# A change to a kernel

A Trainium2 kernel in raw Bass for eight cores. Each change is traced through the code before it is run; then its result is given, and at the end why.

## The inputs

From the reference program:

~~~python
kernel_name = 'mk_xattn_seq_d4_seqx_r4_e0c585'
~~~

The reference program's inputs, by name, type and shape, before any split over the cores:

~~~text
x: float32 [8, 256, 256]
ctx_1024: float32 [8, 256, 256]
mask_Bx1x1xS2_if1: int32 [8, 1, 1, 256]
mask_Bx1xSxS2_if1: int32 [8, 1, 256, 256]
L0_xattn_sa_wq: float32 [256, 256]
L0_xattn_sa_bq: float32 [256]
L0_xattn_sa_wk: float32 [256, 256]
L0_xattn_sa_bk: float32 [256]
L0_xattn_sa_wv: float32 [256, 256]
L0_xattn_sa_bv: float32 [256]
L0_xattn_sa_wo: float32 [256, 256]
L0_xattn_sa_bo: float32 [256]
L0_xattn_ca_wq: float32 [256, 256]
L0_xattn_ca_bq: float32 [256]
L0_xattn_ca_wk: float32 [256, 256]
L0_xattn_ca_bk: float32 [256]
L0_xattn_ca_wv: float32 [256, 256]
L0_xattn_ca_bv: float32 [256]
L0_xattn_ca_wo: float32 [256, 256]
L0_xattn_ca_bo: float32 [256]
L0_xattn_ffn_w1: float32 [1024, 256]
L0_xattn_ffn_b1: float32 [1024]
L0_xattn_ffn_w2: float32 [256, 1024]
L0_xattn_ffn_b2: float32 [256]
L0_xattn_ln1_g: float32 [256]
L0_xattn_ln1_b: float32 [256]
L0_xattn_ln2_g: float32 [256]
L0_xattn_ln2_b: float32 [256]
L0_xattn_ln3_g: float32 [256]
L0_xattn_ln3_b: float32 [256]
L1_xattn_e_wq: float32 [256, 256]
L1_xattn_e_wk: float32 [256, 256]
L1_xattn_e_wv: float32 [256, 256]
L1_xattn_e_wm: float32 [256, 256]
L1_xattn_e_w1: float32 [256, 512]
L1_xattn_e_w2: float32 [512, 256]
L1_xattn_e_g1: float32 [256]
L1_xattn_e_b1: float32 [256]
L1_xattn_e_g2: float32 [256]
L1_xattn_e_b2: float32 [256]
L1_xattn_d_wq0: float32 [256, 256]
L1_xattn_d_wk0: float32 [256, 256]
L1_xattn_d_wv0: float32 [256, 256]
L1_xattn_d_wm0: float32 [256, 256]
L1_xattn_d_wq1: float32 [256, 256]
L1_xattn_d_wk1: float32 [256, 256]
L1_xattn_d_wv1: float32 [256, 256]
L1_xattn_d_wm1: float32 [256, 256]
L1_xattn_d_w1: float32 [256, 512]
L1_xattn_d_w2: float32 [512, 256]
L1_xattn_d_g0: float32 [256]
L1_xattn_d_b0: float32 [256]
L1_xattn_d_g1: float32 [256]
L1_xattn_d_b1: float32 [256]
L1_xattn_d_g2: float32 [256]
L1_xattn_d_b2: float32 [256]
L2_xattn_sa_ln_g: float32 [256]
L2_xattn_sa_ln_b: float32 [256]
L2_xattn_sa_in_w: float32 [768, 256]
L2_xattn_sa_in_b: float32 [768]
L2_xattn_sa_out_w: float32 [256, 256]
L2_xattn_sa_out_b: float32 [256]
L2_xattn_ca_q_ln_g: float32 [256]
L2_xattn_ca_q_ln_b: float32 [256]
L2_xattn_ca_kv_ln_g: float32 [256]
L2_xattn_ca_kv_ln_b: float32 [256]
L2_xattn_ca_in_w: float32 [768, 256]
L2_xattn_ca_in_b: float32 [768]
L2_xattn_ca_out_w: float32 [256, 256]
L2_xattn_ca_out_b: float32 [256]
L2_xattn_moe_ln_g: float32 [256]
L2_xattn_moe_ln_b: float32 [256]
L2_xattn_router_w: float32 [8, 256]
L2_xattn_router_b: float32 [8]
L2_xattn_e_fc1_w: float32 [8, 1024, 256]
L2_xattn_e_fc1_b: float32 [8, 1024]
L2_xattn_e_fc2_w: float32 [8, 256, 1024]
L2_xattn_e_fc2_b: float32 [8, 256]
L3_xattn_mmha_wq: float32 [256, 256]
L3_xattn_mmha_wq_b: float32 [256]
L3_xattn_mmha_wk: float32 [256, 256]
L3_xattn_mmha_wk_b: float32 [256]
L3_xattn_mmha_wv: float32 [256, 256]
L3_xattn_mmha_wv_b: float32 [256]
L3_xattn_mmha_wo: float32 [256, 256]
L3_xattn_mmha_wo_b: float32 [256]
L3_xattn_mha_wq: float32 [256, 256]
L3_xattn_mha_wq_b: float32 [256]
L3_xattn_mha_wk: float32 [256, 256]
L3_xattn_mha_wk_b: float32 [256]
L3_xattn_mha_wv: float32 [256, 256]
L3_xattn_mha_wv_b: float32 [256]
L3_xattn_mha_wo: float32 [256, 256]
L3_xattn_mha_wo_b: float32 [256]
L3_xattn_ln1_g: float32 [256]
L3_xattn_ln1_b: float32 [256]
L3_xattn_ln2_g: float32 [256]
L3_xattn_ln2_b: float32 [256]
L3_xattn_ln3_g: float32 [256]
L3_xattn_ln3_b: float32 [256]
L3_xattn_ffn_w1: float32 [256, 1024]
L3_xattn_ffn_b1: float32 [1024]
L3_xattn_ffn_w2: float32 [1024, 256]
L3_xattn_ffn_b2: float32 [256]
~~~

## The kernel

This version passes the check below. Parts that the changes do not touch are left out, as marked.

~~~python
from contextlib import ExitStack
import numpy as np
import concourse.bass as bass
from concourse import mybir
F32 = mybir.dt.float32
F32R = mybir.dt.float32r
BF16 = mybir.dt.bfloat16
I32 = mybir.dt.int32
U32 = mybir.dt.uint32
ALU = mybir.AluOpType
ACT = mybir.ActivationFunctionType
AX = mybir.AxisListType
P = 128
B = 8
S = 256
# ... lines 16 to 36 left out
UNITS = ["L0s", "L0c", "L0f1", "L0f2", "L1e", "L1ef", "L1s", "L1c", "L1df", "L2s", "L2c"] + \
# ... lines 38 to 43 left out
ROWS = {"L0s": ["L0_xattn_sa_bv", "L0_xattn_sa_bo", "L0_xattn_ln1_g", "L0_xattn_ln1_b"],
# ... lines 45 to 47 left out
        "L1s": ["L1_xattn_d_g0", "L1_xattn_d_b0"], "L1c": ["L1_xattn_d_g1", "L1_xattn_d_b1"],
# ... lines 49 to 59 left out
        "@L2_xattn_sa_in_b:0", "@L2_xattn_sa_in_b:1", "@L2_xattn_ca_in_b:0", "@L2_xattn_ca_in_b:1",
        "L3_xattn_mmha_wq_b", "L3_xattn_mmha_wk_b", "L3_xattn_mha_wq_b", "L3_xattn_mha_wk_b",
        "L2_xattn_sa_ln_g", "L2_xattn_sa_ln_b", "L2_xattn_ca_q_ln_g", "L2_xattn_ca_q_ln_b",
        "L2_xattn_ca_kv_ln_g", "L2_xattn_ca_kv_ln_b", "L2_xattn_moe_ln_g", "L2_xattn_moe_ln_b",
        "L3_xattn_ln1_g", "L3_xattn_ln1_b", "L3_xattn_ln2_g", "L3_xattn_ln2_b",
        "L3_xattn_ln3_g", "L3_xattn_ln3_b"]
COFF = {}
_o = 0
for _n, _k in [(n, NF) for n in COLS] + [("L0_xattn_ffn_b1", 8), ("L3_xattn_ffn_b1", 8),
                                         ("experts", NE * FE // P), ("router_w", NF * NE), ("router_b", NE),
                                         ("iota", NE), ("key_ones", 1), ("query_ones", 1), ("even", 1), ("odd", 1), ("heads", 2 * 2 * G), ("ident", P),
                                         ("blocks", LB)]:
    COFF[_n] = _o
    _o += _k
NCOLS = _o
WARM = {
    "L0s": dict(front=0, turned=6, rows=0, columns=0, weighted=0, spread=0),
    "L0c": dict(front=4, turned=0, rows=0, columns=0, weighted=0, spread=0),
    "L2s": dict(front=20, turned=0, rows=0, columns=0, weighted=0, spread=0),
    "L2c": dict(front=0, turned=0, rows=0, columns=0, weighted=0, spread=0),
# ... lines 80 to 87 stand in the diff
    "Experts": dict(front=18, turned=4, logits=6),
}
def piece(x):
    return slice(x * PIECE, (x + 1) * PIECE)
class Mark:
    def __init__(self, sem, base):
        self.sem, self.base = sem, base
    def at(self, k):
        return self.sem, self.base + k
class Core:
    def __init__(self, nc, ctx, d):
        self.nc, self.ctx, self.d = nc, ctx, d
        sb = lambda n, s, t=F32: ctx.enter_context(nc.sbuf_tensor(n, s, t))
        def two_kinds(n, s):
            with nc.sbuf_tensor(n, s, F32) as plain:
                pass
            return plain, sb(n + "_r", s, F32R)
        self.sems, self.counts = {}, {}
        self.X = sb("X", [P, NT, D])
        self.C = sb("C", [P, NT, D])
        self.xn = sb("xn", [P, NT, D])
        self.ctx_in = sb("ctx_in", [P, NT, D])
# ... lines 110 to 163 left out
        self.psum = ctx.enter_context(nc.psum_tensor("psum", [P, 8, 512], F32))
# ... lines 165 to 173 left out
    def keep_warm(self, pe, n, bank):
        for _ in range(n):
            pe.matmul(self.psum[:, bank, :], self.ident_bf[:, :], self.still,
                      start=True, stop=True)
# ... lines 178 to 182 left out
    def bank(self, i, a=2):
# ... lines 184 to 191 left out
    def unit_ready(self, name):
        i = UINDEX[name]
        return self.unit_in[i % RING].sem, 16 * (i // RING + 1)
# ... lines 195 to 199 left out
class Turn:
    BANKS = 0, 2
    def __init__(self, c, src, ready, out, ln=None, by_tile=True, takes=1):
        self.c, self.src, self.ready, self.out, self.ln = c, src, ready, out, ln
        self.behind = [NT - 1 - t if by_tile else 0 for t in range(NT)]
        self.turned = c.mark("turned", NF)
        self.taken_a = c.mark("turn_taken_act", takes)
        self.taken_v = c.mark("turn_taken_dve", takes)
    def tensor(self, pe):
        c = self.c
        ready, last = self.ready
        pe.wait_ge(*self.taken_a.at(0))
        pe.wait_ge(*self.taken_v.at(0))
        for t in range(NT):
            pe.wait_ge(ready, last - self.behind[t])
            for f in range(NF):
                m = pe.transpose(c.psum[:, self.BANKS[f], t * P:(t + 1) * P], self.src[:, t, f * P:(f + 1) * P], c.ident)
                if t == NT - 1:
                    m.then_inc(self.turned.sem, 1)
    def scalar(self, a):
        c = self.c
        a.wait_ge(*self.turned.at(1))
# ... lines 222 to 226 left out
    def vector(self, v):
        c = self.c
        v.wait_ge(*self.turned.at(2))
# ... lines 230 to 237 left out
class SplitTurn(Turn):
    def __init__(self, c, src, ready, ln=None):
        super().__init__(c, src, ready, c.xT, ln, takes=1 if ln else 0)
        self.hi_a, self.hi_v = c.mark("turn_hi_act", 1 if ln else NF), c.mark("turn_hi_dve", 1 if ln else 0)
        self.lo = c.mark("turn_lo", NF)
    def scalar(self, a):
        c = self.c
        if self.ln:
            a.wait_ge(*self.turned.at(1))
            gain = dict(bias=c.col(self.ln[1], 0), scale=c.col(self.ln[0], 0))
# ... lines 248 to 250 left out
        for f in range(NF):
            a.wait_ge(*self.turned.at(f + 1))
            a.activation(c.xh[:, f, :], c.half(self.BANKS[f]), ACT.Copy).then_inc(self.hi_a.sem, 1)
    def vector(self, v):
        c = self.c
        if self.ln:
            v.wait_ge(*self.turned.at(NF))
# ... lines 258 to 291 left out
class Norm:
    def __init__(self, c, src, ready):
        self.c, self.src, self.from_ = c, src, ready
        self.r = Rstd(c)
        self.normed = c.mark("normed", NT)
        self.ready = self.normed.at(NT)
# ... lines 298 to 304 left out
    def apply(self, v):
        c = self.c
        v.wait_ge(*self.r.rstd.at(1))
        for t in range(NT):
            v.tensor_scalar(c.xn[:, t, :], self.src[:, t, :], c.mv[:, t, 0:1], c.rstd[:, t:t + 1],
# ... lines 310 to 313 left out
class Finish:
    def __init__(self, c, kind, layer, state, state_ready, bias, g):
# ... lines 316 to 319 left out
        self.ready = self.x_done.at(NT)
# ... lines 321 to 324 left out
    def gpsimd(self, pool):
        c = self.c
        row = self.bias if self.kind != "inner" else self.g + 1
        pool.wait_ge(*c.rows_ready(self.layer))
        pool.wait_ge(*self.from_)
        pool.wait_ge(*self.x_done.at(0))
        pool.tensor_tensor(c.xb[:, :, :], self.state[:, :, :],
                           c.row(self.layer, row).unsqueeze(1).broadcast_to([P, NT, D]), ALU.add
                           ).then_inc(self.xb.sem, 1)
# ... lines 334 to 376 left out
class Attention:
# ... lines 378 to 383 left out
    def __init__(self, c, name, state_ready, bq, bk, kind, g, mask=None, ln=None, kvT=None, kv_ready=None, by_tile=True):
        self.c, self.name, self.bq, self.bk, self.mask = c, name, bq, bk, mask
        self.cross = kvT is not None
# ... lines 387 to 389 left out
        self.norm = Norm(c, c.X, state_ready) if ln else None
        self.turn = Turn(c, c.xn if ln else c.X, self.norm.ready if ln else state_ready, c.xT, ln, by_tile)
# ... lines 392 to 412 left out
        self.fin = Finish(c, kind, name, c.X, state_ready, 1, g)
        self.ready = self.fin.ready
        c.unit_done[name] = self.fin.out_psum.at(NT)
        self.fill = None
        self.start = None
        self.next = None
# ... lines 419 to 423 left out
    def step(self, engine):
        if self.fill:
            next(self.fill[engine])
    def k_proj(self, pe, f):
        project_features(self.c, pe, self.c.half(self.K_BANK[f]), self.c.unit(self.name), NF * D, D, f, self.kvT
                         ).then_inc(self.k_psum.sem, 1)
# ... lines 430 to 432 left out
    def v_proj(self, pe, t):
        c = self.c
        w, out = c.unit(self.name), c.bank(self.V_BANK)
        for k in range(NF):
            a = 2 * NF * D + k * D
            m = pe.matmul(out[:, t, :], self.kvT[:, k, t * P:(t + 1) * P], w[:, a:a + D], start=k == 0, stop=k == NF - 1)
        if t == NT - 1:
            m.then_inc(self.v_psum.sem, 1)
    def own_values(self, pe, t):
        self.keys_there(pe, 1, 1)
        pe.wait_ge(*self.c.unit_ready(self.name))
        if self.fill:
            pe.wait_ge(*self.values_bank)
        self.v_proj(pe, t)
# ... lines 447 to 573 left out
    def values(self, pe, b, k):
# ... lines 575 to 582 left out
        if self.fill and b == self.BLOCKS // 2 and k == 0:
# ... lines 584 to 615 left out
    def product(self, pe, f):
# ... lines 617 to 619 left out
        for t in range(NT):
# ... lines 621 to 623 left out
            if f == NF - 1:
                m.then_inc(self.fin.out_psum.sem, 1)
# ... lines 626 to 634 left out
    def context_keys(self, pe, f):
        pe.wait_ge(*self.c.unit_ready(self.name))
        pe.wait_ge(*self.kv_ready)
        self.k_proj(pe, f)
    def front(self, pe):
        c = self.c
        warm = WARM[self.name]
        if self.cross:
            self.context_keys(pe, 1)
            for t in range(NT):
                self.v_proj(pe, t)
            self.stack_k(pe, 0)
        c.keep_warm(pe, warm["front"], self.GUARD_BANK)
# ... lines 648 to 652 left out
        c.keep_warm(pe, warm["turned"], self.GUARD_BANK)
        if self.start:
# ... lines 655 to 659 left out
            for f in range(NF):
                self.k_proj(pe, f)
# ... lines 662 to 665 left out
            self.start.turn_context(pe)
        else:
            pe.wait_ge(*c.unit_ready(self.name))
            self.turn.done(pe)
            for f in range(NF):
                self.q_proj(pe, f)
                if not self.cross:
                    self.k_proj(pe, f)
# ... lines 674 to 677 left out
        if self.start:
            for mark in self.start.ready:
# ... lines 680 to 687 left out
        c.keep_warm(pe, warm["rows"], self.GUARD_BANK)
        self.score_rows(pe, 4)
        self.score_rows(pe, 5)
    def middle_self(self, pe):
# ... lines 692 to 694 left out
        if self.fill:
# ... lines 696 to 704 left out
        if self.fill:
# ... lines 706 to 712 left out
        if self.fill:
# ... lines 714 to 738 left out
    def middle_cross(self, pe):
# ... lines 740 to 743 left out
        if self.fill:
# ... lines 745 to 747 left out
        else:
            self.c.keep_warm(pe, WARM[self.name]["columns"], 5)
# ... lines 750 to 783 left out
    def tensor(self, pe):
        c = self.c
        warm = WARM[self.name]
        self.front(pe)
# ... lines 788 to 802 left out
        c.keep_warm(pe, warm["weighted"], 5)
        self.sums(pe, 1, 1)
        self.product(pe, 0)
        self.spread_reciprocals(pe, 1)
        if self.next:
            self.next.context_keys(pe, 0)
        else:
            c.keep_warm(pe, warm["spread"], 5)
        self.product(pe, 1)
# ... lines 812 to 847 left out
    def scalar(self, a):
# ... lines 849 to 851 left out
        if self.norm:
            self.norm.scalar(a)
# ... lines 854 to 860 left out
        if self.start:
# ... lines 862 to 865 left out
            self.start.take_context(a)
# ... lines 867 to 883 left out
        for b in range(self.BLOCKS):
            if b >= 2:
                a.wait_ge(*self.pv.at(b - 1))
            for n in range(self.UNITS):
# ... lines 888 to 890 left out
                bias = dict(bias=c.key_bias[:, k:k + 1]) if self.mask == "keys" else {}
# ... lines 892 to 900 left out
        if self.next:
            self.next.k_split(a, 0)
        self.fin.scalar(a)
# ... lines 904 to 994 left out
    def vector(self, v):
        c = self.c
        if self.norm:
            self.norm.find(v)
            if self.cross:
                self.k_rest(v, 0)
            self.norm.apply(v)
# ... lines 1002 to 1047 left out
        if self.next and not self.next.norm:
            self.next.k_rest(v, 0)
        self.fin.vector(v)
    def gpsimd(self, pool):
        c = self.c
        if self.start:
            self.start.double_context(pool)
        pool.wait_ge(*self.maxed.at(1))
        self.fin.gpsimd(pool)
        self.step("gpsimd")
        if self.start:
            self.start.set_keys(pool)
        for layer, *which in self.ahead:
            layer.split_ahead(pool, *which)
    def sync(self, sp):
        pass
def three_pass(pe, out, lh, ll, rh, rl, first, last):
    pe.matmul(out, lh, rh, start=first, stop=False)
    pe.matmul(out, lh, rl, start=False, stop=False)
    return pe.matmul(out, ll, rh, start=False, stop=last)
class FeedForward:
    BANKS = (1, 3, 4, 5, 6, 7)
    def __init__(self, c, name, units, hi_slots, hidden, state, state_ready, b1, kind, bias, g, ln=None, full=None):
        self.full = c.hid if full is None else full
        self.hid_hi, self.hid_lo = c.tile(0), c.tile(3)
        self.banks = len(self.BANKS)
# ... lines 1074 to 1080 stand in the diff
        self.n = hidden // P
        self.w_hi, self.w_lo = c.mark("ffn_weights_hi", PIECES * len(units)), c.mark("ffn_weights_lo", PIECES * len(units))
        self.hid_psum = c.mark("hidden_psum", self.n)
        self.hi, self.lo = c.mark("hidden_hi", self.n), c.mark("hidden_lo", self.n)
        self.full_a, self.full_v = c.mark("hidden_act", self.n // 2), c.mark("hidden_dve", self.n // 2)
        self.fin = Finish(c, kind, name, state, state_ready, bias, g)
        self.ready = self.fin.ready
        c.unit_done[units[0]] = self.hid_psum.at(self.n)
        c.unit_done[units[-1]] = self.fin.out_psum.at(NT)
    def weights(self, m):
        i = UINDEX[self.units[m]] % RING
        return self.c.hi[self.hi_slots[m]], self.c.ring_lo[i]
    def split_ahead(self, pool, m):
        c = self.c
        w = c.unit(self.units[m])
        hi, lo = self.weights(m)
        pool.wait_ge(*c.unit_ready(self.units[m]))
        if self.place_left:
            pool.wait_ge(*self.place_left[m])
        for x in range(PIECES):
# ... lines 1101 to 1106 left out
    def taken(self, j):
        return (self.full_a, self.full_v)[j % 2].at(j // 2 + 1)
    def tensor(self, pe):
        c, n = self.c, self.n
        if self.fill:
            next(self.fill["tensor"])
        c.keep_warm(pe, WARM[self.name]["front"], self.BANKS[0])
        self.turn.tensor(pe)
        if self.beside:
            self.beside.turn(pe)
        c.keep_warm(pe, WARM[self.name]["turned"], self.BANKS[0])
        pe.wait_ge(*self.w_lo.at(PIECES))
        self.turn.hi_done(pe)
        wh, wl = self.weights(0)
        for j in range(n):
            if j >= self.banks:
                pe.wait_ge(*self.taken(j - self.banks))
            out = c.half(self.BANKS[j % self.banks])
            columns = [slice(k * self.hidden + j * P, k * self.hidden + (j + 1) * P) for k in range(NF)]
            for k in range(NF):
                pe.matmul(out, wh[:, columns[k]], c.xh[:, k, :], start=k == 0, stop=False)
                pe.matmul(out, wl[:, columns[k]], c.xh[:, k, :], start=False, stop=False)
            if j == 0:
                self.turn.done(pe)
# ... lines 1131 to 1145 stand in the diff
                q = slice(t * P, (t + 1) * P)
                m = three_pass(pe, c.half(2 * t), self.hid_hi[:, j, q], self.hid_lo[:, j, q], wh[:, a:a + D], wl[:, a:a + D],
                               j == 0, j == n - 1)
                if j == n - 1:
                    m.then_inc(self.fin.out_psum.sem, 1)
    def scalar(self, a):
        c = self.c
        if self.norm:
            self.norm.scalar(a)
        if self.fill:
            next(self.fill["scalar"])
        self.turn.scalar(a)
        if self.beside:
            self.beside.take(a)
        for j in range(self.n):
            a.wait_ge(*self.hid_psum.at(j + 1))
            bias = dict(bias=c.col(self.b1, j)) if self.b1 else {}
            src = c.half(self.BANKS[j % self.banks])
# ... lines 1164 to 1173 stand in the diff
        if self.norm:
            self.norm.vector(v)
        self.turn.vector(v)
        for j in range(self.n):
            if j % 2:
                v.wait_ge(*self.hi.at(j + 1))
                src = c.half(self.BANKS[j % self.banks])
                if self.b1:
                    i = v.tensor_scalar(self.full[:, j, :], src, c.col(self.b1, j), 0.0, ALU.add, ALU.max)
                else:
                    i = v.tensor_scalar(self.full[:, j, :], src, 0.0, None, ALU.max)
                i.then_inc(self.full_v.sem, 1)
# ... lines 1186 to 1193 stand in the diff
        if self.fill:
            next(self.fill["gpsimd"])
    def sync(self, sp):
        pass
class LinearAttention:
    Q, K, V, KV, MSG = (1, 2), 3, 4, 5, 6
    TURNED = 1, 3
# ... lines 1201 to 1212 stand in the diff
        self.k_psum, self.k_ex, self.k_rl, self.ke = mk(kv + "k_psum", 1), mk(kv + "k_exp", 1), mk(kv + "k_relu", 1), mk(kv + "k", 1)
        self.v_psum, self.vo, self.kv_psum, self.bd = mk(kv + "v_psum", 1), mk(kv + "v", 1), mk(kv + "kv_psum", 1), mk(kv + "blocks", 1)
        self.msg_psum, self.den, self.rcp, self.ms = mk("lin_msg_psum", 1), mk("lin_den", 1), mk("lin_rcp", 1), mk("lin_msg", NT)
        self.msg_turned, self.mt_a, self.mt_v = mk("lin_turned", NF), mk("lin_turned_act", 1), mk("lin_turned_dve", 1)
        self.fin = Finish(c, "inner", name, state, state_ready, None, g)
        self.ready = self.fin.ready
        c.unit_done[name] = self.fin.out_psum.at(NT)
        part = lambda i: c.hid[:, 2 * i:2 * i + 2, :]
        self.t_ex, self.t_rl, self.t_kex, self.t_krl = part(0), part(1), part(2), part(3)
        self.qT, self.kt, self.mT, self.vo_sb, self.bd_sb, self.kvT = c.rcp, c.on, c.y, c.vo, c.bd, c.xT
        if self.cross:
            self.t_kex, self.t_krl = c.pv_sb[:, 0, :, :], c.pv_sb[:, 1, :, :]
            self.kt, self.vo_sb, self.kvT = c.picked, c.vo_ctx, c.cT
            self.bd_sb = c.pv_sb[:, 0, :, :].rearrange("p i s -> p (i s)")[:, 0:NF * LB].rearrange("p (f n) -> p f n", f=NF)
        self.KVP = c.psum[:, self.KV, 0:NF * LB].rearrange("p (f n) -> p f n", f=NF)
        self.MSP = c.psum[:, self.MSG:self.MSG + NT, 0:NF * LB].rearrange("p t (f n) -> p t f n", f=NF)
    def k_proj(self, pe):
        project_tokens(self.c, pe, self.c.bank(self.K), self.c.unit(self.name), NF * D, self.kvT).then_inc(self.k_psum.sem, 1)
    def v_proj(self, pe):
        project_tokens(self.c, pe, self.c.bank(self.V), self.c.unit(self.name), 2 * NF * D, self.kvT).then_inc(self.v_psum.sem, 1)
    def kv(self, pe):
        pe.wait_ge(*self.ke.at(1))
        pe.wait_ge(*self.vo.at(1))
        for f in range(NF):
            for t in range(NT):
                m = pe.matmul(self.KVP[:, f, :], self.kt[:, t, f * P:(f + 1) * P], self.vo_sb[:, t, f, :], start=t == 0, stop=t == NT - 1)
        m.then_inc(self.kv_psum.sem, 1)
    def turn_context(self, pe):
        c = self.c
        pe.wait_ge(*self.context_ready)
        for f in range(NF):
            for t in range(NT):
                m = pe.transpose(c.bank(self.C_TURN)[:, f, t * P:(t + 1) * P], self.context[:, t, f * P:(f + 1) * P], c.ident)
        m.then_inc(self.c_turned.sem, 1)
    def take_context(self, a):
        a.wait_ge(*self.c_turned.at(1))
        a.activation(self.kvT[:, :, :], self.c.bank(self.C_TURN), ACT.Copy).then_inc(self.c_taken.sem, 1)
# ... lines 1250 to 1263 stand in the diff
            self.k_proj(pe)
            self.v_proj(pe)
        for f in range(NF):
            project_features(c, pe, c.half(self.Q[f]), w, 0, D, f, c.xT).then_inc(self.q_psum.sem, 1)
# ... lines 1268 to 1281 stand in the diff
            for t in range(NT):
                m = pe.transpose(c.psum[:, self.TURNED[f], t * P:(t + 1) * P], c.z[:, t, f * P:(f + 1) * P], c.ident)
            m.then_inc(self.msg_turned.sem, 1)
        c.keep_warm(pe, WARM[self.name]["product"], self.MSG)
        for f in range(NF):
            pe.wait_ge(*(self.mt_a, self.mt_v)[f].at(1))
            for t in range(NT):
                a = 3 * NF * D + f * D
                m = pe.matmul(c.half(2 * t), self.mT[:, f, t * P:(t + 1) * P], w[:, a:a + D], start=f == 0, stop=f == NF - 1,
                              skip_group_check=True)
                if f == NF - 1:
                    m.then_inc(self.fin.out_psum.sem, 1)
    def k_parts(self, a):
        k = self.c.bank(self.K)
        a.wait_ge(*self.k_psum.at(1))
        a.activation(self.t_kex, k, ACT.Exp).then_inc(self.k_ex.sem, 1)
        a.activation(self.t_krl, k, ACT.Relu).then_inc(self.k_rl.sem, 1)
    def take_values(self, a):
        a.wait_ge(*self.v_psum.at(1))
# ... lines 1301 to 1311 stand in the diff
        for f in range(NF):
# ... lines 1313 to 1324 stand in the diff
            v.scalar_tensor_tensor(self.kt[:, :, :], self.t_kex, 1.0, self.t_krl, ALU.min, ALU.add).then_inc(self.ke.sem, 1)
        for f in range(NF):
            v.wait_ge(*self.q_ex.at(f + 1))
            v.wait_ge(*self.q_rl.at(f + 1))
# ... lines 1329 to 1336 stand in the diff
        v.reciprocal(c.lrcp[:, :, :, :], c.lden[:, :, :, :]).then_inc(self.rcp.sem, 1)
        v.wait_ge(*self.rcp.at(1))
        for t in range(NT):
            v.tensor_tensor(c.z[:, t, :].rearrange("p (f j d) -> p f j d", f=NF, d=LD),
                            self.MSP[:, t, :, 0:P].rearrange("p f (j d) -> p f j d", d=LD),
                            c.lrcp[:, t, :, :].unsqueeze(3).broadcast_to([P, NF, P // LD, LD]), ALU.mult
                            ).then_inc(self.ms.sem, 1)
        v.wait_ge(*self.msg_turned.at(2))
        v.tensor_copy(self.mT[:, 1, :], c.half(self.TURNED[1])).then_inc(self.mt_v.sem, 1)
        self.fin.vector(v)
    def heads_apart(self, v):
        c = self.c
        v.wait_ge(*self.kv_psum.at(1))
        blocks = c.cols[:, COFF["blocks"]:COFF["blocks"] + LB]
        v.tensor_tensor(self.bd_sb[:, :, :], self.KVP, blocks.unsqueeze(1).broadcast_to([P, NF, LB]), ALU.mult).then_inc(self.bd.sem, 1)
    def put_keys_together(self, pool):
        pool.wait_ge(*self.k_ex.at(1))
        pool.tensor_scalar(self.kt[:, :, :], self.t_kex, 1.0, None, ALU.min).then_inc(self.k_min.sem, 1)
        pool.wait_ge(*self.k_min.at(1))
# ... lines 1356 to 1364 stand in the diff
    BANK = 7
    def __init__(self, c, context_ready):
        self.c = c
        self.place_left = None
        self.bank_left = None
        self.norm = Norm(c, c.ctx_in, context_ready)
        self.turned, self.taken = c.mark("normed_context_turned", 1), c.mark("normed_context_taken", NF)
        self.ready = self.taken.at(NF)
    def turn(self, pe):
        c = self.c
        pe.wait_ge(*self.norm.ready)
        pe.wait_ge(*self.bank_left)
        for f in range(NF):
            for t in range(NT):
                m = pe.transpose(c.bank(self.BANK)[:, f, t * P:(t + 1) * P], c.xn[:, t, f * P:(f + 1) * P], c.ident)
        m.then_inc(self.turned.sem, 1)
    def take(self, a):
        c = self.c
        a.wait_ge(*self.turned.at(1))
        for f in range(NF):
            a.activation(c.ctxnT[:, f, :], c.bank(self.BANK)[:, f, :], ACT.Identity, bias=c.col("L2_xattn_ca_kv_ln_b", f),
                         scale=c.col("L2_xattn_ca_kv_ln_g", f)).then_inc(self.taken.sem, 1)
    def apply(self, v):
        v.wait_ge(*self.place_left)
        self.norm.apply(v)
class ContextLayers:
    BANK = 7
    HIDDEN = 7, 6
    STEPS = 13
    def __init__(self, c, state_ready):
        self.c, self.from_ = c, state_ready
        mk = lambda name, k: c.mark("context_" + name, k)
        self.psum, self.taken = mk("psum", self.STEPS), mk("taken", self.STEPS)
        self.exp, self.keys, self.queries = mk("exp", 2), mk("keys", 2), mk("queries", 2)
        self.den, self.rcp, self.message = mk("den", NT), mk("reciprocal", NT), mk("message", NT)
        self.stats, self.mv = mk("ln_stats", 2 * NT), mk("ln_mv", 2 * NT)
        self.log, self.rstd = mk("ln_log", 2), mk("ln_rstd", 2)
        self.xb, self.scaled, self.done = mk("plus_bias", 2), mk("scaled", 2 * NT), mk("done", 2 * NT)
        self.ready = self.done.at(2 * NT)
        self.bank = c.bank(self.BANK)
        self.norm = None
# ... lines 1406 to 1412 stand in the diff
            for t in range(NT):
                m = pe.transpose(self.bank[:, f, t * P:(t + 1) * P], src[:, t, f * P:(f + 1) * P], self.c.ident)
        m.then_inc(self.psum.sem, 1)
    def tensor(self, pe):
        c = self.c
        w, w1 = c.unit("L1e"), c.unit("L1ef")
        blocks = self.bank.rearrange("p a n -> p (a n)")[:, 0:NF * LB].rearrange("p (f n) -> p f n", f=NF)
        pe.wait_ge(*self.from_)
        self.turn(pe, c.C, 1)
        yield
        pe.wait_ge(*c.unit_ready("L1e"))
        pe.wait_ge(*self.taken.at(1))
        project_tokens(c, pe, self.bank, w, NF * D, c.cT).then_inc(self.psum.sem, 1)
        yield
        pe.wait_ge(*self.taken.at(2))
        project_tokens(c, pe, self.bank, w, 2 * NF * D, c.cT).then_inc(self.psum.sem, 1)
        yield
        pe.wait_ge(*self.taken.at(3))
        for f in range(NF):
# ... lines 1432 to 1434 left out
        pe.wait_ge(*self.taken.at(4))
# ... lines 1436 to 1441 left out
        pe.wait_ge(*self.queries.at(2))
        for t in range(NT):
            pe.wait_ge(*self.taken.at(5 + t))
# ... lines 1445 to 1448 left out
        pe.wait_ge(*self.taken.at(7))
        self.turn(pe, c.xn, 8)
        yield
        pe.wait_ge(*self.taken.at(8))
# ... lines 1453 to 1462 left out
        pe.wait_ge(*self.taken.at(9))
# ... lines 1464 to 1467 left out
        pe.wait_ge(*c.unit_ready("L1ef"))
        hidden = 4 * P
        pe.wait_ge(*self.taken.at(10))
# ... lines 1471 to 1475 left out
        pe.wait_ge(*self.taken.at(12))
        pe.wait_ge(*self.norm.ready)
# ... lines 1478 to 1483 left out
    def take(self, a, out, n, func=ACT.Copy):
        a.wait_ge(*self.psum.at(n))
        a.activation(out, self.bank, func).then_inc(self.taken.sem, 1)
    def scalar(self, a):
# ... lines 1488 to 1495 left out
        a.activation(c.vo[:, :, :, 0:P], self.bank.rearrange("p t (f n) -> p t f n", f=NF), ACT.Copy).then_inc(self.taken.sem, 1)
# ... lines 1497 to 1515 left out
        self.norm.norm.scalar(a)
        yield
        yield
        for j in range(2):
            a.wait_ge(*self.psum.at(11 + j))
            a.activation(c.hid[:, 2 * j:2 * j + 2, :], c.bank(self.HIDDEN[j]), ACT.Relu).then_inc(self.taken.sem, 1)
# ... lines 1522 to 1531 left out
    def vector(self, v):
# ... lines 1533 to 1536 left out
        psum = self.bank.rearrange("p a n -> p (a n)")[:, 0:NF * LB].rearrange("p (f n) -> p f n", f=NF)
        blocks = c.cols[:, COFF["blocks"]:COFF["blocks"] + LB]
        v.tensor_tensor(c.bd[:, :, :], psum, blocks.unsqueeze(1).broadcast_to([P, NF, LB]), ALU.mult).then_inc(self.taken.sem, 1)
        yield
        for t in range(NT):
# ... lines 1542 to 1546 left out
            v.tensor_tensor(c.xn[:, t, :].rearrange("p (f j d) -> p f j d", f=NF, d=LD),
                            psum[:, :, 0:P].rearrange("p f (j d) -> p f j d", d=LD),
                            c.lrcp[:, t, :, :].unsqueeze(3).broadcast_to([P, NF, P // LD, LD]), ALU.mult
                            ).then_inc(self.taken.sem, 1)
# ... lines 1551 to 1558 left out
        self.norm.norm.find(v)
        yield
        self.norm.apply(v)
# ... lines 1562 to 1566 left out
    def moments(self, v, i):
        c = self.c
        v.wait_ge(*self.taken.at((9, 13)[i]))
# ... lines 1570 to 1574 left out
    def end(self, v, i):
# ... lines 1576 to 1578 left out
        v.wait_ge(*c.rows_ready(layer))
        for t in range(NT):
            v.scalar_tensor_tensor(self.y[i][:, t, :], self.y[i][:, t, :], c.ctx_mv[:, t, 0:1], c.row(layer, 0),
                                   ALU.subtract, ALU.mult).then_inc(self.scaled.sem, 1)
        v.wait_ge(*self.scaled.at(NT * (i + 1)))
        v.wait_ge(*self.rstd.at(i + 1))
        v.wait_ge(*self.xb.at(i + 1))
        for t in range(NT):
            v.scalar_tensor_tensor(c.C[:, t, :], self.y[i][:, t, :], c.ctx_rstd[:, t:t + 1], self.plus[i][:, t, :],
                                   ALU.mult, ALU.add).then_inc(self.done.sem, 1)
    def gpsimd(self, pool):
        for i, (out, mark) in enumerate(((self.kt, self.keys), (self.qT, self.queries))):
            pool.wait_ge(*self.exp.at(i + 1))
            pool.wait_ge(*self.taken.at(2 * i + 2))
            pool.tensor_scalar(out, self.exps, 1.0, None, ALU.min).then_inc(mark.sem, 1)
            pool.wait_ge(*mark.at(1))
            pool.tensor_tensor(out, out, self.relus, ALU.add).then_inc(mark.sem, 1)
        yield
        c = self.c
        for i, layer in enumerate(("L1e", "L1ef")):
# ... lines 1599 to 1604 stand in the diff
                               ).then_inc(self.xb.sem, 1)
            yield
class Experts:
    NB = FE // P // 2
    BANKS = (3, 4, 5, 1)
    LAST_OUT = 0, 2
    OUT = 6
    AHEAD = HI_SLOTS // 2
    def __init__(self, c, state_ready, ln):
        self.c = c
        self.norm = Norm(c, c.X, state_ready)
        self.turn = Turn(c, c.xn, self.norm.ready, c.hT, ln)
        mk = c.mark
        self.x_hi, self.x_lo = mk("moe_x_hi", 1), mk("moe_x_lo", 1)
        self.lg_psum, self.step, self.top = mk("logits_psum", 1), mk("gate_step", 10), mk("gate_top", 2 * NT)
        self.gate_exp, self.gate_turned, self.gateT = mk("gate_exp", 1), mk("gate_turned", 1), mk("gate_rows", 1)
        self.bias_psum = mk("expert_bias_psum", 1)
        n = NE * self.NB
        self.hid_psum, self.gelu = mk("expert_hidden_psum", n), mk("gelu", 2 * n)
        self.hid_hi, self.hid_lo = mk("expert_hidden_hi", n), mk("expert_hidden_lo", n)
# ... lines 1625 to 1627 left out
        self.ready = self.mixed.at(NT * (NE + 1))
# ... lines 1629 to 1648 left out
    def make_hi(self, eng, copy, e, m):
# ... lines 1650 to 1652 left out
        eng.wait_ge(*c.unit_ready(f"E{e}{m + 1}"))
        eng.wait_ge(*self.place_left(e, m))
        copy(hi[:, :], w[:, :]).then_inc(self.hi_done[m][who].sem, 1)
    def make_lo(self, eng, e, m, at=slice(0, UNIT)):
# ... lines 1657 to 1659 left out
        eng.wait_ge(*self.c.unit_ready(f"E{e}{m + 1}"))
        eng.tensor_tensor(lo[:, at], w[:, at], hi[:, at].bitcast(F32), ALU.subtract).then_inc(self.lo_done[m][who].sem, 1)
    def split_ahead(self, pool, e, m):
        who_hi, n_hi, who_lo, n_lo = self.plan[e, m]
        w, lo, hi = self.unit(e, m)
        pool.wait_ge(*self.c.unit_ready(f"E{e}{m + 1}"))
# ... lines 1666 to 1709 left out
    def tensor(self, pe):
        c = self.c
        c.keep_warm(pe, WARM["Experts"]["front"], self.OUT)
        self.turn.tensor(pe)
        c.keep_warm(pe, WARM["Experts"]["turned"], self.OUT)
# ... lines 1715 to 1721 left out
        c.keep_warm(pe, WARM["Experts"]["logits"], self.OUT)
# ... lines 1723 to 1739 left out
    def scalar(self, a):
        c = self.c
        self.norm.scalar(a)
# ... lines 1743 to 1775 left out
    def vector(self, v):
        c = self.c
        self.norm.vector(v)
# ... lines 1779 to 1830 left out
    def gpsimd(self, pool):
        for e in range(self.AHEAD, NE):
            for m in range(2):
                if self.plan[e, m][2] == "pool":
                    for x in range(PIECES):
                        self.make_lo(pool, e, m, piece(x))
        pool.wait_ge(self.lo_done[1]["pool"].sem, self.plan[NE - 1, 1][3])
        pool.wait_ge(*self.out.at(NE - 1))
        for x in range(PIECES):
            pool.memset(self.c.other_half(0)[:, piece(x)], 0.0).then_inc(self.zeros.sem, 1)
        pool.wait_ge(*self.zeros.at(PIECES))
    def sync(self, sp):
        pass
def program(nc, d):
    with ExitStack() as ctx:
# ... lines 1846 to 1868 left out
        first_in = [c.mark(f"first_{n}_in", 16) for n in ("queries", "keys")]
        x_in, cols_in, ctx_in = c.mark("x_in", 16), c.mark("cols_in", 16), c.mark("context_in", 16)
# ... lines 1871 to 1886 left out
        def load_rows(sp, i):
            name = RLAYERS[i]
            if i >= ROW_SLOTS:
                sp.wait_ge(*layers[RLAYERS[i - ROW_SLOTS]].ready)
# ... lines 1891 to 1894 left out
        class Start:
            def sync(self, sp):
# ... lines 1897 to 1903 left out
                sp.dma_start(c.ctx_in[:, :, :], d["ctx"]).then_inc(ctx_in.sem, 16)
# ... lines 1905 to 1915 left out
            def tensor(self, pe):
                pe.wait_ge(*set_up.at(1))
                for _ in range(WARM["start"]):
# ... lines 1919 to 1928 left out
            def gpsimd(self, pool):
                pool.memset(c.sel[:, :, :, :].bitcast(F32), 0.0).then_inc(sel_zero.sem, 1)
                pool.wait_ge(*sel_zero.at(1))
                for i in range(2):
                    pool.memset(c.other_half(i), 0.0).then_inc(zeros.sem, 1)
                    pool.wait_ge(*zeros.at(i + 1))
                pool.memset(c.vx[:, :, :, :, :], 1.0).then_inc(zeros.sem, 1)
                for i in range(2):
                    pool.memset(c.negb[i][:, :, :, :], 0.0).then_inc(zeros.sem, 1)
                for vo in (c.vo, c.vo_ctx):
                    pool.memset(vo[:, :, :, P:LB], 1.0).then_inc(zeros.sem, 1)
                pool.dma_start(causal[0], d["causal_q"]).then_inc(causal_in.sem, 16)
                pool.dma_start(causal[1], d["causal_k"]).then_inc(causal_in.sem, 16)
                pool.dma_start(c.b2[:, :], d["b2"]).then_inc(c.b2_in.sem, 16)
# ... lines 1943 to 1956 left out
            def turn_context(self, pe):
                pe.wait_ge(*ctx_in.at(16))
                for f in range(NF):
                    for t in range(NT):
                        m = pe.transpose(c.bank(1)[:, f, t * P:(t + 1) * P], c.ctx_in[:, t, f * P:(f + 1) * P], c.ident)
                m.then_inc(ctx_turned.sem, 1)
            def take_context(self, a):
                a.wait_ge(*ctx_turned.at(1))
                a.activation(c.ctxT[:, :, :], c.bank(1), ACT.Copy).then_inc(ctx_taken.sem, 1)
            def double_context(self, pool):
                pool.wait_ge(*ctx_in.at(16))
                pool.tensor_tensor(c.C[:, :, :], c.ctx_in[:, :, :], c.ctx_in[:, :, :], ALU.add).then_inc(doubled.sem, 1)
# ... lines 1969 to 1977 left out
        l0s = add(Attention(c, "L0s", x_in.at(16), "L0_xattn_sa_bq", "L0_xattn_sa_bk", "post", 2, mask="self", by_tile=False))
        ctxn = ContextNorm(c, ctx_taken.at(1))
        l0c = add(Attention(c, "L0c", l0s.ready, "L0_xattn_ca_bq", "L0_xattn_ca_bk", "post", 2, mask="keys",
                            kvT=c.ctxT, kv_ready=ctx_taken.at(1)))
        l0s.next, l0s.start = l0c, start
        start.first_ready = [m.at(16) for m in first_in]
        start.cast = ident_set.at(1)
        start.selected = [m.at(3) for m in sel_set]
        start.ready = (mask_set.at(1), zeros.at(7), ctx_taken.at(1))
        start.columns_ready = mask_set.at(2)
        context = ContextLayers(c, doubled.at(1))
        l0f = add(FeedForward(c, "L0f", ("L0f1", "L0f2"), (0, 1), 1024, c.X, l0c.ready, "L0_xattn_ffn_b1", "post", 0, 1, full=c.hid_l0))
        fill = dict.fromkeys(("tensor", "scalar", "vector", "gpsimd"))
        l0s.fill_left, l0c.fill_left = context.taken.at(7), context.taken.at(10)
        l0s.values_bank = context.taken.at(2)
        l0s.fill = l0c.fill = l0f.fill = fill
        l0f.banks -= 1
        context.norm = l0f.beside = ctxn
        ctxn.place_left = context.taken.at(8)
# ... lines 1997 to 2003 stand in the diff
        l2c = add(Attention(c, "L2c", l2s.ready, "@L2_xattn_ca_in_b:0", "@L2_xattn_ca_in_b:1", "pre", 0,
                            ln=ln("L2_xattn_ca_q_ln"), kvT=c.ctxnT, kv_ready=ctxn.ready))
        l2s.next = l2c
        moe = add(Experts(c, l2c.ready, ln("L2_xattn_moe_ln")))
        l3s = add(Attention(c, "L3s", moe.ready, "L3_xattn_mmha_wq_b", "L3_xattn_mmha_wk_b", "pre", 0, mask="causal",
                            ln=ln("L3_xattn_ln1")))
        l3c = add(Attention(c, "L3c", l3s.ready, "L3_xattn_mha_wq_b", "L3_xattn_mha_wk_b", "pre", 0,
                            ln=ln("L3_xattn_ln2"), kvT=c.ctxT, kv_ready=ctx_taken.at(1)))
        l3s.next = l3c
        l3s.zeros = moe.zeros.at(PIECES)
        l3f = add(FeedForward(c, "L3f", ("L3f1", "L3f2"), (0, 1), 1024, c.X, l3c.ready, "L3_xattn_ffn_b1", "pre", 0, 0,
                              ln=ln("L3_xattn_ln3")))
        stored = c.mark("stored", 16 * NT)
        l0s.ahead = [(l0f, 0), (l0f, 1)]
        l2s.ahead = [(moe, 0, 0), (moe, 0, 1)]
        l2c.ahead = [(moe, 1, 0), (moe, 1, 1)]
        l3s.ahead = [(l3f, 0), (l3f, 1)]
        l3f.place_left = [moe.out.at(NE - 1)] * 2
        layers.update({"L0s": l0s, "L0c": l0c, "L0f": l0f, "L1e": context, "L1ef": context, "L1s": l1s, "L1c": l1c,
                       "L1df": l1df, "L2s": l2s, "L2c": l2c, "L3s": l3s, "L3c": l3c, "L3f": l3f})
        with nc.Block() as block:
            @block.sync
            def _(sp):
# ... lines 2027 to 2043 left out
                for t in range(NT):
                    sp.wait_ge(*l3f.fin.x_done.at(t + 1))
# ... lines 2046 to 2048 left out
            def _(pe):
                fill["tensor"] = context.tensor(pe)
# ... lines 2051 to 2055 left out
            def _(a):
                fill["scalar"] = context.scalar(a)
# ... lines 2058 to 2060 left out
            def _(v):
                fill["vector"] = context.vector(v)
# ... lines 2063 to 2065 left out
            def _(pool):
                fill["gpsimd"] = context.gpsimd(pool)
                for s in stages:
                    s.gpsimd(pool)
                    if s is l1s:
# ... lines 2071 to 2142 left out
~~~

## The check

Each version is built for the chip and then run in the instruction-level simulator with its race detector on. The run must end, and the outputs must be finite and agree with the reference within bounds. A version can fail by a data race, a semaphore race, a deadlock, NaN or inf, wrong values, a read of memory that it has not written, or a refusal by the build. The simulator fills memory that was never written with NaN and refuses most reads of bytes that still belong to an earlier tile. The race detector takes semaphore waits and drains, with what follows from them, as order. Queue order serves between TensorE's matmuls and transposes, except in the row-tile case below; on another engine it does not order a compute instruction's write after an earlier compute instruction's read, whatever the distance. It also counts as data races, when nothing orders them, two engines on one PSUM bank and 32-partition quadrant, reads included; two matmuls from different row tiles of one tiling mode into one bank and quadrant; and two Pool instructions in which different Q7 cores both read or both write the same 16 partitions, the cores being counted from each operand's start partition. A wait on an engine's compute instruction covers its earlier compute instructions. Most reads of SBUF or PSUM bytes last written under another tensor's name are refused, padding included.

## Change 1, to the kernel above

~~~diff
--- before.py
+++ after.py
@@ -80,8 +80,8 @@
     "L3s": dict(front=12, turned=0, rows=0, columns=0, weighted=0, spread=0),
     "L3c": dict(front=0, turned=0, rows=0, columns=0, weighted=0, spread=0),
     "L0f": dict(front=1, turned=1),
-    "L1s": dict(front=3, turned=2, queries=2, message=6, product=1),
-    "L1c": dict(front=11, turned=3, queries=6, message=6, product=1),
+    "L1s": dict(front=1, turned=2, queries=1, message=1, product=1),
+    "L1c": dict(front=3, turned=3, queries=6, message=6, product=1),
     "L1df": dict(front=12, turned=3),
     "L3f": dict(front=14, turned=4),
     "start": 7,
@@ -1074,7 +1074,6 @@
         self.place_left = None
         self.fill = None
         self.beside = None
-        self.after = None
         self.c, self.name, self.units, self.hi_slots, self.hidden, self.b1 = c, name, units, hi_slots, hidden, b1
         self.norm = Norm(c, state, state_ready) if ln else None
         self.turn = SplitTurn(c, c.xn if ln else state, self.norm.ready if ln else state_ready, ln)
@@ -1131,15 +1130,11 @@
             for k in range(NF):
                 m = pe.matmul(out, wh[:, columns[k]], c.xl[:, k, :], start=False, stop=k == NF - 1)
             m.then_inc(self.hid_psum.sem, 1)
-        if self.fill:
-            next(self.fill["tensor"])
         one = len(self.units) == 1
         pe.wait_ge(*self.w_lo.at(PIECES * len(self.units)))
         wh, wl = self.weights(len(self.units) - 1)
         off = NF * self.hidden if one else 0
         for j in range(n):
-            if self.after and j == n - 1:
-                self.after.turn_context(pe)
             pe.wait_ge(*self.lo.at(j + 1))
             a = off + j * D
             for t in range(NT):
@@ -1164,10 +1159,6 @@
             a.activation(self.hid_hi[:, j, :], src, ACT.Relu, **bias).then_inc(self.hi.sem, 1)
             if j % 2 == 0:
                 a.activation(self.full[:, j, :], src, ACT.Relu, **bias).then_inc(self.full_a.sem, 1)
-        if self.fill:
-            next(self.fill["scalar"])
-        if self.after:
-            self.after.take_context(a)
         self.fin.scalar(a)
     def vector(self, v):
         c = self.c
@@ -1186,8 +1177,6 @@
             v.wait_ge(*self.taken(j))
             v.tensor_tensor(self.hid_lo[:, j, :], self.full[:, j, :], self.hid_hi[:, j, :].bitcast(F32), ALU.subtract
                             ).then_inc(self.lo.sem, 1)
-        if self.fill:
-            next(self.fill["vector"])
         self.fin.vector(v)
     def gpsimd(self, pool):
         self.fin.gpsimd(pool)
@@ -1201,12 +1190,13 @@
     def __init__(self, c, name, state, state_ready, g, context=None, context_ready=None):
         self.c, self.name = c, name
         self.next = None
+        self.fill = self.bank_left = None
         self.turn = Turn(c, state, state_ready, c.xT)
         self.cross = context is not None
         mk = c.mark
         if self.cross:
             self.context, self.context_ready = context, context_ready
-            self.C_TURN, self.K, self.V, self.KV = 7, 6, 5, 4
+            self.C_TURN, self.K, self.V, self.KV = 0, 4, 5, 3
             self.c_turned, self.c_taken, self.k_min = mk("lin_context_turned", 1), mk("lin_context_taken", 1), mk("lin_k_min", 1)
         self.q_psum, self.q_ex, self.q_rl, self.qe = (mk("lin_" + n, NF) for n in ("q_psum", "q_exp", "q_relu", "q"))
         kv = "lin_context_" if self.cross else "lin_"
@@ -1250,14 +1240,14 @@
     def tensor(self, pe):
         c = self.c
         w = c.unit(self.name)
-        if self.next:
-            pe.wait_ge(*c.unit_ready(self.next.name))
-            pe.wait_ge(*self.next.c_taken.at(1))
-            self.next.k_proj(pe)
-            self.next.v_proj(pe)
-        c.keep_warm(pe, WARM[self.name]["front"], self.MSG + 1)
+        if self.fill:
+            next(self.fill["tensor"])
+        if self.cross:
+            self.v_proj(pe)
+            self.kv(pe)
+        c.keep_warm(pe, WARM[self.name]["front"], self.MSG)
         self.turn.tensor(pe)
-        c.keep_warm(pe, WARM[self.name]["turned"], self.MSG + 1)
+        c.keep_warm(pe, WARM[self.name]["turned"], self.MSG)
         pe.wait_ge(*c.unit_ready(self.name))
         self.turn.done(pe)
         if not self.cross:
@@ -1268,14 +1258,20 @@
         if not self.cross:
             self.kv(pe)
         if self.next:
-            self.next.kv(pe)
+            self.next.turn_context(pe)
         c.keep_warm(pe, WARM[self.name]["queries"], self.MSG)
         pe.wait_ge(*self.qe.at(NF))
         pe.wait_ge(*self.bd.at(1))
+        if self.fill:
+            pe.wait_ge(*self.bank_left)
         for t in range(NT):
             for f in range(NF):
                 m = pe.matmul(self.MSP[:, t, f, :], self.qT[:, f, t * P:(t + 1) * P], self.bd_sb[:, f, :], start=True, stop=True)
         m.then_inc(self.msg_psum.sem, 1)
+        if self.next:
+            pe.wait_ge(*c.unit_ready(self.next.name))
+            pe.wait_ge(*self.next.c_taken.at(1))
+            self.next.k_proj(pe)
         c.keep_warm(pe, WARM[self.name]["message"], self.TURNED[0])
         pe.wait_ge(*self.ms.at(NT))
         for f in range(NF):
@@ -1301,11 +1297,11 @@
         a.activation(self.vo_sb[:, :, :, 0:P], self.c.bank(self.V).rearrange("p t (f n) -> p t f n", f=NF), ACT.Copy).then_inc(self.vo.sem, 1)
     def scalar(self, a):
         c = self.c
-        if self.next:
-            self.next.k_parts(a)
+        if self.cross:
+            self.take_values(a)
         self.turn.scalar(a)
-        if self.next:
-            self.next.take_values(a)
+        if self.fill:
+            next(self.fill["scalar"])
         if not self.cross:
             self.k_parts(a)
             self.take_values(a)
@@ -1313,12 +1309,20 @@
             a.wait_ge(*self.q_psum.at(f + 1))
             a.activation(self.t_ex[:, f, :], c.half(self.Q[f]), ACT.Exp).then_inc(self.q_ex.sem, 1)
             a.activation(self.t_rl[:, f, :], c.half(self.Q[f]), ACT.Relu).then_inc(self.q_rl.sem, 1)
+        if self.next:
+            self.next.take_context(a)
         a.wait_ge(*self.msg_turned.at(1))
         a.activation(self.mT[:, 0, :], c.half(self.TURNED[0]), ACT.Copy).then_inc(self.mt_a.sem, 1)
+        if self.next:
+            self.next.k_parts(a)
         self.fin.scalar(a)
     def vector(self, v):
         c = self.c
         self.turn.vector(v)
+        if self.fill:
+            next(self.fill["vector"])
+        if self.cross:
+            self.heads_apart(v)
         if not self.cross:
             v.wait_ge(*self.k_ex.at(1))
             v.wait_ge(*self.k_rl.at(1))
@@ -1329,8 +1333,6 @@
             v.scalar_tensor_tensor(self.qT[:, f, :], self.t_ex[:, f, :], 1.0, self.t_rl[:, f, :], ALU.min, ALU.add).then_inc(self.qe.sem, 1)
         if not self.cross:
             self.heads_apart(v)
-        if self.next:
-            self.next.heads_apart(v)
         v.wait_ge(*self.msg_psum.at(1))
         v.tensor_scalar(c.lden[:, :, :, :], self.MSP[:, :, :, P:LB], 1e-6, None, ALU.add).then_inc(self.den.sem, 1)
         v.wait_ge(*self.den.at(1))
@@ -1356,9 +1358,9 @@
         pool.wait_ge(*self.k_rl.at(1))
         pool.tensor_tensor(self.kt[:, :, :], self.kt[:, :, :], self.t_krl, ALU.add).then_inc(self.ke.sem, 1)
     def gpsimd(self, pool):
+        self.fin.gpsimd(pool)
         if self.next:
             self.next.put_keys_together(pool)
-        self.fin.gpsimd(pool)
     def sync(self, sp):
         pass
 class ContextNorm:
@@ -1406,7 +1408,7 @@
         slot = [c.hid[:, 2 * i:2 * i + 2, :] for i in range(4)]
         self.exps, self.relus, self.kt, self.qT = slot
         self.mT = slot[0]
-        self.y, self.plus = (slot[1], slot[2]), (slot[2], slot[3])
+        self.y, self.plus = (slot[1], c.xn[:, :, :]), (slot[2], c.ctx_in[:, :, :])
         c.unit_done["L1e"], c.unit_done["L1ef"] = self.psum.at(9), self.psum.at(13)
     def turn(self, pe, src, n):
         for f in range(NF):
@@ -1599,6 +1601,7 @@
             pool.wait_ge(*c.rows_ready(layer))
             if i:
                 pool.wait_ge(*self.done.at(NT))
+                pool.wait_ge(*self.norm.norm.ready)
             else:
                 pool.wait_ge(*self.taken.at(5))
             pool.tensor_tensor(self.plus[i], c.C[:, :, :], c.row(layer, 1).unsqueeze(1).broadcast_to([P, NT, D]), ALU.add
@@ -1997,7 +2000,8 @@
         ctxn.bank_left = context.taken.at(11)
         l1s = add(LinearAttention(c, "L1s", c.X, l0f.ready, 0))
         l1c = add(LinearAttention(c, "L1c", c.X, l1s.ready, 0, context=c.C, context_ready=context.ready))
-        l1s.next = l0f.after = l1c
+        l1s.next = l1c
+        l1s.fill, l1s.bank_left = fill, context.taken.at(context.STEPS)
         l1df = add(FeedForward(c, "L1df", ("L1df",), (3,), 512, c.X, l1c.ready, None, "inner", None, 0))
         l2s = add(Attention(c, "L2s", l1df.ready, "@L2_xattn_sa_in_b:0", "@L2_xattn_sa_in_b:1", "pre", 0,
                             ln=ln("L2_xattn_sa_ln")))
~~~

### Trace

1. The hunks in order.
- WARM: fewer warming matmuls in L1s and L1c.
- FeedForward: `after` goes, and one `next(self.fill[...])` goes from each of tensor, scalar and vector.
- LinearAttention init: `fill` and `bank_left` are added; for L1c the banks become C_TURN 0, K 4, V 5, KV 3.
- tensor: the fill step comes first; L1c's v_proj and kv move into L1c; warming moves to bank 6; turn_context (bank 0) and k_proj (bank 4) of L1c run inside L1s; `bank_left` is waited before bank 7.
- scalar and vector: the fill comes after the turn; take_context, k_parts, take_values and heads_apart move.
- gpsimd: `fin` comes before put_keys_together.
- ContextLayers: `y[1]` becomes `c.xn`, `plus[1]` becomes `c.ctx_in`, and the pool gets a wait on `norm.norm.ready`.
- program: L1s gets `fill` and `context.taken.at(13)`.

2. Generator counts. L0f's tensor and scalar each called `next` twice and its vector once. Now tensor and scalar call once in L0f and once in L1s, and vector once in L1s. Pool keeps its call in L0f. Each engine makes the same number of calls, so no extra StopIteration arises. The last tensor segment holds `pe.wait_ge(*self.taken.at(12))` and `self.norm.ready`. The latter needs `beside.turn`, which follows L0f's first `next`, so it is the segment that moved.

3. Can the moved segments deadlock? PE in L1s emits context product 13, then turns X (needs L0f.ready). Scalar does turn.scalar, then the fill (psum 13, statistics). Vector does turn.vector (`turned.at(2)`), then moments, end(1). None of these needs a later PE instruction. End(1) waits xb 2, which the pool gives in L0f after `done.at(NT)` and `normed.at(NT)`; both come from vector steps before L0f's removed one, since L0f's beside.turn already needs the norm. PE then waits `context_ready`, done 4, in `turn_context`, and vector gets there before its q work. Scalar's own chain is fill, k_parts, q loop, and only then take_context. PE has issued q_proj, v_proj and kv before turn_context, and kv needs ke (vector) and vo (scalar), both after the fill and both needing only PE work issued before kv. No cycle.

4. Do ring or row loads close a cycle? L1ef's slot is freed at psum 13, now at the start of L1s, and context.ready comes later. The sync queue's order is left out. Product 13 and done 4 need units L1e and L1ef, rows L1ef, L0f and X; these precede L1s in UNITS. A load behind the late marks is for a later unit, and neither mark needs L1s weights or rows. The printed lines show no cycle.

5. Buffer `c.xn` as `y[1]`. ContextNorm writes xn; PE reads it in beside.turn. PE waits `self.norm.ready` (both ctxnT takes) before psum 13, and the taker waits psum 13. So the write to xn follows the reads. L0f turns from X, not xn, and L1s, L1c and L1df use no xn; L2s's norm comes far later. Shape [P, 2, 256] fits the old slot.

6. Buffer `c.ctx_in` as `plus[1]`. Readers: PE turn_context, whose result ContextNorm awaits through ctx_taken; the norm's find and apply on vector, covered by `norm.norm.ready`; and double_context on Pool itself. Pool does not order a write after an earlier read by queue. `doubled` was waited by PE's `self.from_`, and `done.at(NT)` descends from it. Closed. The later cross attentions read ctxT, not ctx_in.

7. `c.hid` in L1s. Context hidden values occupy hid 0..3 until product 13. That lifetime now spans the rest of L0f, whose own buffers are hid_l0, tile(0) and tile(3); their layout is left out. L1s writes parts 0 and 1 only after q_psum, a PE completion after product 13. Parts 2 and 3 are written after k_psum, also after it; `plus[0]` in part 2 was read before done 2, which preceded psum 10. The old `y[1]` and `plus[1]`, in parts 2 and 3, would have collided with t_kex and t_krl; the new places remove that.

8. Banks 6 and 7 in L1s. Warming on bank 6 follows the fill, which waited taken 12, the reader of HIDDEN[1]=6. Bank 7 was taken by ContextNorm before norm.ready. Does a message matmul meet the scalar's read of product 13? `pe.wait_ge(*self.bank_left)` is taken 13, before MSP writes banks 6 and 7. Closed. The "queries" warming touches bank 6 only.

9. Banks of L1c's early work. Bank 0: L1s's turn was taken (`turn.done`) before turn_context writes it; the product into half(0) comes after PE waited c_taken. Bank 4: L1s values were taken, since kv waited vo; L1c's keys go there, and neither L1s's turned pair (1, 3) nor its product (0, 2) touches it. The "message" warming on bank 1 follows `qe.at(NF)`, hence both reads of Q.

10. L1c start. v_proj writes bank 5: L1s's KVP was read by heads_apart, and PE waited bd. kv writes bank 3: L1s's TURNED[1] was read by vector, and PE waited mt_v. Later L1c transposes into bank 3 after `bd.at(1)`, which closes the read of KVP. Bank 6 warming follows L1s's `ms.at(NT)`. Values: PE v_proj, scalar take_values first in L1c.scalar, PE kv. Scalar reaches it after L1s.fin.scalar, which needs only L1s work.

11. Keys of L1c. Scalar: c_taken, then mt_a, then k_parts into pv_sb. PE issues k_proj before the message turn, so k_psum arrives. Pool: fin first (X, rows), then min and add into picked with waits k_ex, k_min, k_rl. Putting fin first matters, since k_ex is now late while xb is wanted by L1s.fin. PE's kv waits ke. heads_apart writes bd_sb over t_kex in pv_sb[:, 0], after kv_psum, which follows ke, hence Pool's read. Closed.

12. cT is written by take_context after c_turned, a PE mark later than the hidden matmuls 11 and 12 that read it. `vo_ctx` has its ones from Start, covered by `zeros.at(7)`: 2+1+2+2=7. c.C: end(1) writes it after xb 2 (Pool's read) and after the transpose for psum 10. L1c's transpose waits done 4.

13. Semaphores: mark creation order is unchanged, and each moved increment stays on its engine in the order of its waits. The `turned` and `lin_` marks grow by layer as before, and the moved L1c ones, `k_min` apart, have their own `lin_context_` names.

14. The riskiest new access is the message matmul into bank 7 beside the context's last read, closed by `bank_left`; next is Pool's write of ctx_in, closed by `norm.norm.ready`. What remains uncertain is unseen: the sync order and the aliases of hid_l0 and the tiles. The forecast is a pass.

Verdict before the run: it passes the check (chance of passing: 83 in 100).

### Result

The version passed the check. It also gave the right result on a Trainium2 chip.

## Why change 1 passed

A near version failed with a data race:

~~~text
PsumBankConflict: PSUM bank conflict (core 0): Activation READ(psum) and the earlier PE WRITE(psum) both use PSUM bank 7, partitions 0-31, and nothing orders them: the earlier instruction is PE instruction #610 and engine Activation is only synchronized with PE instructions through #607.
Prior Instruction I-1025 :  PE Matmult out=[dt.float32@psum_set+3584:[[4096, 128], [1, 512]]] in=[dt.bfloat16@ident_bf_set:[[128, 128], [0, 4], [1, 128]], dt.bfloat16@ident_bf_set:[[128, 128], [1, 128]]] start_tensor_calc=True stop_tensor_calc=True tile_size=(128, 128) tile_position=(0, 0) 
[cut]
~~~

From that version to this one:

~~~diff
--- before.py
+++ after.py
@@ -1246,7 +1246,7 @@
             self.v_proj(pe)
             self.kv(pe)
-        c.keep_warm(pe, WARM[self.name]["front"], self.MSG + 1)
+        c.keep_warm(pe, WARM[self.name]["front"], self.MSG)
         self.turn.tensor(pe)
-        c.keep_warm(pe, WARM[self.name]["turned"], self.MSG + 1)
+        c.keep_warm(pe, WARM[self.name]["turned"], self.MSG)
         pe.wait_ge(*c.unit_ready(self.name))
         self.turn.done(pe)
~~~

L1s now issues the context's last product itself, through `next(self.fill["tensor"])`. That product sits in bank 7 (`BANK = 7`) until the Activation read behind taken 13. PE does not wait for that read before warming, so anything it issues next must stay off bank 7. `self.MSG` is 6. Bank 6's last context reader, of `HIDDEN[1]`, is covered by `pe.wait_ge(*self.taken.at(12))`, which PE passes within the fill. Bank 7 is next written by the messages, after `pe.wait_ge(*self.bank_left)`, taken 13.

The near version warmed on `self.MSG + 1`, bank 7. Its message names an Activation read and a PE write from `ident_bf` on bank 7, PE #610, with Activation synchronized only through #607. Activation runs `self.turn.scalar(a)` first, waiting `self.turned.at(1)`, so #610 is likely a `turned` warming matmul issued behind the transposes. The `front` one precedes that signal and so is ordered before the read, but with `start=True` over the whole bank it would overwrite the product; that effect on the values was not run.

The deciding rule is in the PSUM skill page and the message: two engines on one bank and quadrant need an order, whatever the addresses.

The trace in hindsight. The forecast was right. Step 8 decided it: it places warming on bank 6 behind taken 12 and the messages behind taken 13. It did not spell out that the `turned` warming on bank 7 between the fill and `bank_left` would collide, which the near version shows. One aside in step 6 is wrong: the later cross attention L2c reads `c.ctxnT`, not `ctxT`; it does not read `ctx_in` either, so the step's conclusion stands. Steps 2, 3, 5 and 8 lean on `yield` places or on the taker of product 13, which are left out. The doubts on the sync order and on the aliases of `hid_l0` and the tiles brought no failure in this run.

To carry over. When a producer's last step moves in front of another layer's code, list every PE write between it and the wait for its reader, dummy warming matmuls included, and check that each uses a bank whose readers PE has already waited for.
